# A change to a kernel

A Trainium2 kernel in raw Bass. Each change is traced through the code before it is run; then its result is given, and at the end why.

## The inputs

From the reference program:

~~~python
kernel_name = 'mk_sandwich_d2_jaxref_r8_45d5af'
~~~

The reference program's inputs, by name, type and shape:

~~~text
L0_attn_x: float32 [1, 2048, 256]
L0_attn_W_d_q: float32 [85, 256]
L0_attn_b_d_q: float32 [85]
L0_attn_q_norm_g: float32 [85]
L0_attn_q_norm_b: float32 [85]
L0_attn_W_u_q: float32 [256, 85]
L0_attn_b_u_q: float32 [256]
L0_attn_W_d_kv: float32 [136, 256]
L0_attn_b_d_kv: float32 [136]
L0_attn_kv_norm_g: float32 [128]
L0_attn_kv_norm_b: float32 [128]
L0_attn_W_u_kv: float32 [384, 128]
L0_attn_b_u_kv: float32 [384]
L0_attn_W_o: float32 [256, 256]
L0_attn_b_o: float32 [256]
L0_ffn_w_gate: int8 [256, 1024]
L0_ffn_w_up: int8 [256, 1024]
L0_ffn_w_down: int8 [1024, 256]
L0_ffn_s_gate: float32 [1024]
L0_ffn_s_up: float32 [1024]
L0_ffn_s_down: float32 [256]
L1_attn_w_qkv: float32 [768, 256]
L1_attn_b_qkv: float32 [768]
L1_attn_w_out: float32 [256, 256]
L1_attn_b_out: float32 [256]
L1_ffn_w_gate: int8 [256, 1024]
L1_ffn_w_up: int8 [256, 1024]
L1_ffn_w_down: int8 [1024, 256]
L1_ffn_s_gate: float32 [1024]
L1_ffn_s_up: float32 [1024]
L1_ffn_s_down: float32 [256]
~~~

## The kernel

This version passes the check below. Parts that the changes do not touch are left out, as marked.

~~~python
from contextlib import ExitStack
from collections import namedtuple
import numpy as np
import concourse.bass as bass
from concourse import mybir
ALU = mybir.AluOpType
ACT = mybir.ActivationFunctionType
AX = mybir.AxisListType
F32 = mybir.dt.float32
BF16 = mybir.dt.bfloat16
F16 = mybir.dt.float16
I8 = mybir.dt.int8
P = 128
T = 2048
C = 256
NT = T // P
KC = C // P
H = 16
DH = C // H
DQ = C // 3
DKV = C // 2
DN = DH // 2
DR = DH // 2
INTER = 1024
NI = INTER // P
EPS = 1e-5
CH = 512
NCH = T // CH
TPC = CH // P
HG = 4
NG = H // HG
# ... lines 32 to 40 stand in the diff
VW = DH + 1
MASKED = -3.0e38
SCALE = 1.0 / DH ** 0.5
COLS = {"q_g": 0, "q_b": 1, "kv_g": 2, "kv_b": 3, "b_uq": 4, "b_uq_swap": 6, "b_kn": 8, "b_kr": 9,
        "b_qk1": 10, "s_gate": (14, 30), "s_up": (22, 38),
        "cos": 46, "sin": 48}
NCOLS = 50
ROWS = {"b_down": (0, DQ + DKV), "b_v": ((213, 256), (725, 256)), "b_o": ((469, 256), (981, 256)),
# ... lines 49 to 51 left out
RING = 3
SLOTS = 3
PE_LAT, SEM_NS, DVE_NS, LOAD_NS = 160, 80, 70, 20000
STEP_ORDER = [(g, Q) for g in range(NG) for Q in (range(NCH) if g % 2 == 0 else reversed(range(NCH)))]
LEAD, LEAD_REST = 280, 4
Step = namedtuple("Step", "kind n g Q h r c kt off first last hp ring k j sel", defaults=(None,) * 14)
def plan_attention():
    steps = STEP_ORDER
    n_steps = len(steps)
    s_units = [(n, h, r, c) for n, (_, Q) in enumerate(steps) for h in range(HG) for r in range(TPC)
               for c in range(Q + 1)]
    kts = [list(range(TPC * Q, TPC * Q + TPC)) + list(range(TPC * Q)) for _, Q in steps]
    t_list = [(n, i, kt, hp) for n in range(n_steps) for i, kt in enumerate(kts[n]) for hp in range(2)]
# ... lines 65 to 75 left out
    while yt < n_steps:
# ... lines 77 to 88 left out
        if pi < len(pv_list) and pi in exp_end:
            n, i, kt = pv_list[pi]
            if i > 0 or n == 0 or n - 1 in evac:
                cand.append((4.5, max(exp_end[pi], v_free if i == 0 else 0), "PV"))
        if ti < len(t_list):
            n, i, kt, hp = t_list[ti]
# ... lines 95 to 97 left out
        _, ready, kind = min(ready_now) if ready_now else min(cand, key=lambda x: (x[1], x[0]))
        pe = max(pe, ready)
        if kind == "S":
            n, h, r, c = s_units[si]
            g, Q = steps[n]
# ... lines 103 to 115 left out
        elif kind == "MT":
            g, Q = steps[mt]
# ... lines 118 to 124 left out
        elif kind == "YT":
            g, Q = steps[yt]
# ... lines 127 to 132 left out
        elif kind == "T":
            n, i, kt, hp = t_list[ti]
            g, Q = steps[n]
            diag = kt >= TPC * Q
            off = P * (kt - TPC * Q) if diag else 0
# ... lines 138 to 153 left out
        else:
            n, i, kt = pv_list[pi]
            g, Q = steps[n]
            diag = kt >= TPC * Q
            off = P * (kt - TPC * Q) if diag else 0
            sel_used += diag
            pe += 4 * (CH - off) / 2.4 * 1.08
            last = i == len(kts[n]) - 1
            order.append(Step("PV", n, g, Q, kt=kt, off=off, first=i == 0, last=last, j=pi,
# ... lines 163 to 168 left out
def build_program(nc, D, out):
    STEPS, ORDER = plan_attention()
    NSTEP = len(STEPS)
    RING_N = sum(1 for o in ORDER if o.ring is not None)
    T_N = sum(1 for o in ORDER if o.kind == "T")
    PV_N = sum(1 for o in ORDER if o.kind == "PV")
    SEL_N = max(o.sel for o in ORDER if o.kind == "PV" and o.sel is not None)
# ... lines 176 to 182 stand in the diff
        def sem(name):
# ... lines 184 to 194 stand in the diff
        cols = sb("cols", [P, NCOLS], F32)
        rows = sb("rows", [P, NROWS], F32)
        ident = sb("ident", [P, P], F32)
        zeros = sb("zeros", [1, P], BF16)
        ident_bf = sb("ident_bf", [P, P], BF16)
        causal = sb("causal", [P, CH], F32)
        rem = sb("rem", [P, 2, CH], F32)
        parts = sb("parts", [P, PB, 3, CH], BF16)
        y_chunk = sb("y_chunk", [P, 2, CH], F32)
        m_tile = sb("m_tile", [P, 2, HG * TPC, NCH], F32)
        neg_max = sb("neg_max", [P, 2, HG * TPC], F32)
        m_rem = sb("m_rem", [P, 2, HG * TPC], F32)
        m_parts = sb("m_parts", [P, 2, P], BF16)
        m_rows = sb("m_rows", [NM * HG * TPC, 2, P], BF16)
        recip = sb("recip", [P, TPC, HG], F32)
        stats = sb("stats", [P, NT, 2, 6], F32)
        mv = sb("mv", [P, NT, 2, 2], F32)
        std = sb("std", [P, NT, 2], F32)
        rstd = sb("rstd", [P, NT, 2], F32)
        eps = sb("eps", [P, 1], F32)
        ps = ctx.enter_context(nc.psum_tensor("ps", [P, 8, 512], F32))
# ... lines 216 to 233 stand in the diff
        w_down = w_attn[:, 0:KC * 213].rearrange("p (k c) -> p k c", k=KC)
        w_kr = w_attn[:, 426:682].rearrange("p (k c) -> p k c", k=KC)
        w_uq = w_attn[0:DQ, 682:938]
        w_uq_swap = w_attn[0:DQ, 938:1194]
        w_kn = w_attn[:, 1194:1322]
        w_v0 = w_attn[:, 1322:1578]
        w_qkv = w_attn[:, 0:KC * 3 * C].rearrange("p (k c) -> p k c", k=KC)
# ... lines 241 to 243 left out
        w_dn = w_ffn[:, 2 * KC * INTER:].rearrange("p (k c) -> p k c", k=NI)
        psT = ps[:, 0:4, :].rearrange("p (b h) q -> p b h q", b=2)
        RING0, PV_BANK = 4, 7
# ... lines 247 to 249 left out
        def row(name, layer=None):
            a, n = ROWS[name] if layer is None else ROWS[name][layer]
            return rows[:, a:a + n]
        ident_in = sem("ident_in")
        consts_in = sem("consts_in")
        rows_in = sem("rows_in")
        x_in = [sem(f"x_in{i}") for i in range(4)]
        w_in = [sem(f"w_in{L}") for L in range(2)]
        wraw_in = [sem(f"wraw_in{L}") for L in range(2)]
        wffn_done = [sem(f"wffn_done{L}") for L in range(2)]
        setup_done = sem("setup_done")
        ones_in = sem("ones_in")
        out_stored = sem("out_stored")
        def Sems(stage, *names):
            return namedtuple(stage, names)(*[sem(f"{stage}_{n}") for n in names])
        TURN_IN = ("stats_done", "std_done", "rstd_done", "normed", "added")
        TURN_OUT = ("stats2", "var2", "std2", "rstd2", "xhat", "tpose", "moved_a", "moved_v")
        turn = [Sems(f"turn{k}", *(TURN_IN if k > 0 else ()), *(TURN_OUT if k < 4 else ())) for k in range(5)]
        SPLIT = ("u_ps", "hi", "rem", "mid", "lo", "v_ps", "v_sb")
# ... lines 269 to 278 stand in the diff
        ffn = [Sems(f"ffn{L}", "gu_ps", "gate", "fuse", "rem", "lo", "down", "evac", "st") for L in range(2)]
        UNITS = [
            [(kind, 0, c) for c in range(NCH) for kind in ("kr", "q", "kn")] + [("q", 1, c) for c in range(NCH)],
            [("qk", m, c) for c in range(NCH) for m in (0, 2)] + [("qk", m, c) for c in range(NCH) for m in (1, 3)],
        ]
# ... lines 284 to 289 stand in the diff
            n = VU // (NU - EARLY[L])
            return range((u - EARLY[L]) * n, (u - EARLY[L] + 1) * n)
        def unit_dram(L, u):
# ... lines 293 to 304 stand in the diff
                      3: [("down", 3)], 4: [("c", 1), ("z", 2)], 7: [("c", 2), ("z", 3)], 10: [("c", 3)]}
        ACT_BEFORE = {0: [("sqrt", 0), ("sqrt", 1)], 1: [("c", 0), ("sqrt", 2)], 3: [("sqrt", 3)], 4: [("c", 1)],
                      7: [("c", 2)], 10: [("c", 3)]}
        def unit_bias(L, u):
            kind, m, c = UNITS[L][u]
            return {"kr": col("b_kr"), "q": col("b_uq", at=m), "kn": col("b_kn"), "qk": col("b_qk1", at=m)}[kind]
        def before(L, plan, u):
            return plan.get(u, []) if L == 0 else []
# ... lines 313 to 320 stand in the diff
            xin = D["x"].rearrange("(i p) c -> p i c", p=P)
# ... lines 322 to 366 stand in the diff
                             X[:, 4 * g:4 * g + 4, :]).then_inc(out_stored, 16)
            sp.wait_ge(out_stored, 64)
        @block.gpsimd
        def _(pool):
            def load_weights(L):
                if L == 0:
                    pool.dma_start(w_down, D["w_down"]).then_inc(w_in[0], 16)
                    pool.dma_start(w_kr, D["w_kr"]).then_inc(w_in[0], 16)
                    pool.dma_start(w_uq, D["w_uq"]).then_inc(w_in[0], 16)
                    pool.dma_start(w_uq_swap, D["w_uq_swap"]).then_inc(w_in[0], 16)
                    pool.dma_start(w_kn, D["w_kn"]).then_inc(w_in[0], 16)
                    pool.dma_start(w_v0, D["w_v0"]).then_inc(w_in[0], 16)
                else:
                    pool.wait_ge(oproj[0].o_ps, NT // 2)
                    pool.dma_start(w_qkv, D["w_qkv"]).then_inc(w_in[1], 16)
                pool.dma_start(w_o, D["w_o"][L]).then_inc(w_in[L], 16)
            def load_ffn(L):
                if L == 1:
                    pool.wait_ge(wffn_done[0], 3)
                raw = w_raw[:].bitcast(mybir.dt.int32).rearrange("p (s c) -> p s c", s=3)
                for s, name in enumerate(("w_gate", "w_up", "w_dn")):
                    pool.dma_start(raw[:, s, :], D[name][L]).then_inc(wraw_in[L], 16)
            pool.wait_ge(x_in[1], 16)
            pool.dma_start(rows[:], D["rows"].broadcast_to([P, NROWS])).then_inc(rows_in, 16)
# ... lines 391 to 398 stand in the diff
                                        ALU.subtract).then_inc(proj[L].lo, 1)
# ... lines 400 to 421 stand in the diff
                        mp = m_parts[:, o.n % 2, 0:NM * HG * TPC].rearrange("p (h s r) -> p s h r", s=NM, h=HG)
                        c0 = 4 * (L * NSTEP + o.n)
                        pool.wait_ge(s.negmax, L * NSTEP + o.n + 1)
                        if o.n >= 2:
                            pool.wait_ge(s.ring_filled, L * RING_N + MT_RING[o.n - 2] + 1)
                        nc.gpsimd.tensor_copy(mp[:, 0, :, :], nm).then_inc(s.mparts, 1)
                        pool.wait_ge(s.mparts, c0 + 1)
                        nc.gpsimd.tensor_tensor(mr, nm, mp[:, 0, :, :], ALU.subtract).then_inc(s.mparts, 1)
                        pool.wait_ge(s.mparts, c0 + 2)
                        nc.gpsimd.tensor_copy(mp[:, 1, :, :], mr).then_inc(s.mparts, 1)
                        pool.wait_ge(s.mparts, c0 + 3)
                        nc.gpsimd.tensor_tensor(mp[:, 2, :, :], mr, mp[:, 1, :, :], ALU.subtract).then_inc(s.mparts, 1)
# ... lines 434 to 441 stand in the diff
                        pool.wait_ge(s.exp_done, L * T_N + o.k + 1)
                        blk = probs[:, o.j % SLOTS, :, o.off:o.off + P]
# ... lines 444 to 452 stand in the diff
                    load_weights(1)
                for u in range(NCH * NI):
                    c, i = divmod(u, NI)
                    pool.wait_ge(ffn[L].rem, u + 1)
                    if u >= 3:
                        pool.wait_ge(ffn[L].down, u - 2)
                    nc.gpsimd.tensor_tensor(flo_r[:, u % 3, :], frem_r[:, u % 3, :], frem_hi[:, u % 3, :],
                                            ALU.subtract).then_inc(ffn[L].lo, 1)
                    if i in (4, 5) and c > 0:
                        for t in range(2):
# ... lines 463 to 468 stand in the diff
                act.wait_ge(turn[k].stats_done, TPC * (b + 1))
                nc.scalar.activation(std[:, TPC * b:TPC * (b + 1), 0], mv[:, TPC * b:TPC * (b + 1), 0, 1], ACT.Sqrt,
                                     bias=eps[:]).then_inc(turn[k].std_done, 1)
            def sqrt_residual(k, b):
                act.wait_ge(turn[k].stats2, TPC * (b + 1))
                nc.scalar.activation(std[:, TPC * b:TPC * (b + 1), 1], mv[:, TPC * b:TPC * (b + 1), 1, 1], ACT.Sqrt,
                                     bias=eps[:]).then_inc(turn[k].std2, 1)
            def move_transposed(k, b):
                for u in range(2 * b, 2 * b + 2):
                    act.wait_ge(turn[k].tpose, u + 1)
                    src = ps[:, t_bank(k, u), :].rearrange("p (k t) -> p k t", k=KC)
                    if k % 2 == 0:
                        nc.scalar.copy(XT[:, :, u * 2 * P:(u + 1) * 2 * P], src).then_inc(turn[k].moved_a, 1)
                    else:
                        nc.scalar.copy(x16[:, 0, :, u * 2 * P:(u + 1) * 2 * P], src).then_inc(turn[k].moved_a, 1)
            def convert_ffn(L):
                act.wait_ge(wraw_in[L], 48)
                if L == 1:
                    act.wait_ge(ffn[0].down, NCH * NI)
# ... lines 488 to 490 left out
            def split_hi(L, u):
                act.wait_ge(proj[L].u_ps, u + 1)
                if u >= PB:
                    act.wait_ge(parts_stored[L][u % PB], 16 * (u // PB))
                nc.scalar.activation(parts[:, u % PB, 0, :], ps[:, u % 4, :], ACT.Identity,
                                     bias=unit_bias(L, u)).then_inc(proj[L].hi, 1)
            def split_mid(L, u):
                act.wait_ge(proj[L].rem, u + 1)
                nc.scalar.copy(parts[:, u % PB, 1, :], rem[:, u % 2, :]).then_inc(proj[L].mid, 1)
            act.dma_start(ident[:], D["ident"]).then_inc(ident_in, 16)
            act.dma_start(cols[:], D["cols"]).then_inc(consts_in, 16)
            act.dma_start(ident_bf[:], D["ident_bf"]).then_inc(consts_in, 16)
            act.dma_start(causal[:], D["causal"]).then_inc(consts_in, 16)
            act.wait_ge(setup_done, 4)
            act.wait_ge(consts_in, 48)
            for L in range(2):
# ... lines 507 to 534 left out
                for o in ORDER:
                    if o.kind == "T":
                        act.wait_ge(s.t_filled, L * T_N + o.k + 1)
                        if o.j >= SLOTS:
                            act.wait_ge(s.pv_done, L * PV_N + o.j - SLOTS + 1)
                        nc.scalar.activation(probs[:, o.j % SLOTS, 2 * o.hp:2 * o.hp + 2, o.off:CH],
                                             psT[:, o.k % 2, :, o.off:CH], ACT.Exp, scale=SCALE).then_inc(s.exp_done, 1)
                    if o.kind == "PV" and o.last:
                        act.wait_ge(s.pv_done, L * PV_N + o.j + 1)
                        if o.n >= 2:
                            act.wait_ge(s.ring_filled, L * RING_N + YT_RING[o.n - 2] + 1)
                        nc.scalar.copy(y_chunk[:, o.n % 2, :], ps[:, PV_BANK, :]).then_inc(s.y_evac, 1)
# ... lines 547 to 586 left out
        def _(dve):
            def stats_of(tiles, b, which, after, done, ready=None):
# ... lines 589 to 593 left out
                for i in batch:
                    dve.wait_ge(after, i + 1)
                    nc.vector.bn_aggr(mv[:, i, which, :], stats[:, i, which, :]).then_inc(done, 1)
# ... lines 597 to 609 left out
            def add_last(k):
                for i in range(TPC * (NCH - 1), NT):
# ... lines 612 to 614 left out
                    nc.vector.tensor_tensor(X[:, i, :], X[:, i, :], A[:, i, :], ALU.add).then_inc(turn[k].added, 1)
            def normalize_residual(k, b):
                tn = turn[k]
                bs = slice(TPC * b, TPC * (b + 1))
# ... lines 619 to 624 left out
            def low_parts(k, b):
                for u in range(2 * b, 2 * b + 2):
                    dve.wait_ge(turn[k].moved_a, u + 1)
                    sl = slice(u * 2 * P, (u + 1) * 2 * P)
                    nc.vector.tensor_tensor(x16[:, 1, :, sl], ps[:, t_bank(k, u), :].rearrange("p (k t) -> p k t", k=KC),
                                            x16[:, 0, :, sl], ALU.subtract).then_inc(turn[k].moved_v, 1)
            def unit_rem(L, u):
                p = proj[L]
                dve.wait_ge(p.hi, u + 1)
                if u >= 2:
                    dve.wait_ge(p.lo, u - 1)
                nc.vector.scalar_tensor_tensor(rem[:, u % 2, :], ps[:, u % 4, :], unit_bias(L, u), parts[:, u % PB, 0, :],
                                               ALU.add, ALU.subtract).then_inc(p.rem, 1)
# ... lines 638 to 645 stand in the diff
            nc.vector.memset(zeros[:], 0.0).then_inc(setup_done, 1)
            nc.vector.memset(ps[:, PV_BANK, :], 0.0).then_inc(setup_done, 1)
            for L in range(2):
                p = proj[L]
                if L == 0:
                    for b in range(NCH):
# ... lines 652 to 654 left out
                else:
                    normalize_residual(2, NCH - 2)
                    normalize_branch(2, NCH - 1)
                    add_last(2)
                    stats_residual(2, NCH - 1)
                normalize_residual(2 * L, NCH - 1)
                if L == 0:
# ... lines 662 to 664 left out
                    for a, r in ((w_uq, rotary[0:DQ, 0:C]), (w_uq_swap, rotary[0:DQ, C:2 * C])):
# ... lines 666 to 669 left out
                    nc.vector.tensor_tensor(w_uq, w_uq, w_uq_swap, ALU.add).then_inc(p.rot, 1)
# ... lines 671 to 673 left out
                    dve.wait_ge(turn[0].tpose, NT // 2)
                    halves = tuple(enumerate((slice(0, DQ), slice(DQ, DQ + DKV))))
                    def chunk_down(c):
                        first, end = TPC * c, TPC * (c + 1)
                        for i in range(first, end + 2):
                            if i < end:
                                dve.wait_ge(p.down_ps, i + 1)
                                nc.vector.tensor_tensor(c_down[:, i, :], ps[:, 4 + i % 2, 0:DQ + DKV], row("b_down"),
                                                        ALU.add).then_inc(p.down_sb, 1)
# ... lines 683 to 699 left out
                    def chunk_ckv(c):
                        dve.wait_ge(p.zt_ps, c + 1)
                        nc.vector.tensor_scalar(ckv_t[:, c * CH:(c + 1) * CH], ps[:, 7, :], col("kv_g"),
                                                col("kv_b"), ALU.mult, ALU.add).then_inc(p.zkv_sb, 1)
# ... lines 704 to 711 left out
                for o in ORDER:
                    if o.kind == "S":
                        n = CH if o.c < o.Q else P * (o.r + 1)
                        if o.h == o.r == o.c == 0 and o.n >= 2:
                            dve.wait_ge(s.negmax, L * NSTEP + o.n - 1)
# ... lines 717 to 724 left out
                        if o.last:
                            dve.wait_ge(s.ring_free, base + o.ring + 1)
                            if o.n >= 2:
                                dve.wait_ge(s.mparts, 4 * (L * NSTEP + o.n - 1))
                            nc.vector.tensor_reduce(neg_max[:, o.n % 2, :], m_tile[:, o.n % 2, :, 0:o.Q + 1], AX.X,
                                                    ALU.max, negate=True).then_inc(s.negmax, 1)
                    if o.kind == "MT":
                        dve.wait_ge(s.ring_filled, base + o.ring + 1)
                        if o.n >= 2:
                            dve.wait_ge(mrows_in[o.n % 2], L * MROWS_N + 16 * HG * (o.n // 2))
                        src = ps[0:NM * HG * TPC, RING0 + o.ring % RING, 0:P // 2].bitcast(BF16)
                        nc.vector.tensor_copy(m_rows[:, o.n % 2, :], src).then_inc(s.ring_free, 1)
                    if o.kind == "YT":
# ... lines 738 to 741 left out
                        nc.vector.reciprocal(recip[:], y4[:, :, :, DH]).then_inc(s.rcp, 1)
                        dve.wait_ge(s.rcp, L * NSTEP + o.n + 1)
                        dst = Y[:, TPC * o.Q:TPC * (o.Q + 1), o.g * HG * DH:(o.g + 1) * HG * DH]
                        nc.vector.tensor_tensor(dst.rearrange("p r (h d) -> p r h d", h=HG), y4[:, :, :, 0:DH],
                                                recip[:].rearrange("p r (h o) -> p r h o", o=1)
                                                .broadcast_to([P, TPC, HG, DH]), ALU.mult).then_inc(s.ring_free, 1)
                q = oproj[L]
                k1, k2 = 1 + 2 * L, 2 + 2 * L
                def o_value(b):
                    for i in range(TPC * b, TPC * (b + 1)):
                        if i % 2 == 0:
                            dve.wait_ge(q.o_ps, i // 2 + 1)
                        nc.vector.tensor_tensor(A[:, i, :], ps[:, 2 + i // 2 % 2, i % 2 * C:(i % 2 + 1) * C],
                                                row("b_o", L), ALU.add).then_inc(q.o_sb, 1)
# ... lines 756 to 768 left out
                def down_out(c):
                    dve.wait_ge(f.down, NI * (c + 1))
# ... lines 771 to 775 left out
                for u in range(NCH * NI):
                    c, i = divmod(u, NI)
                    dve.wait_ge(f.gate, u + 1)
                    if u >= 3:
                        dve.wait_ge(f.down, u - 2)
                    nc.vector.scalar_tensor_tensor(fuse_r[:, u % 3, :], ps[:, 2 + u % 2, :], col("s_up", layer=L, at=i),
                                                   gate_r[:, u % 2, :], ALU.mult, ALU.mult).then_inc(f.fuse, 1)
# ... lines 783 to 803 left out
        def _(pe):
            def transpose_batch(k, b):
                for u in range(2 * b, 2 * b + 2):
                    if k % 2 == 1 and u >= 2:
                        pe.wait_ge(turn[k].moved_v, u - 1)
                    for t in range(2):
                        i = 2 * u + t
                        pe.wait_ge(turn[k].xhat, i + 1)
                        for kc in range(KC):
                            ins = pe.transpose(ps[:, t_bank(k, u), kc * 2 * P + t * P:kc * 2 * P + (t + 1) * P],
                                               A[:, i, kc * P:(kc + 1) * P], ident[:])
                    ins.then_inc(turn[k].tpose, 1)
            def mm(o, a, b, first, last):
                return pe.matmul(o, a, b, start=first, stop=last)
            def unit_products(L, u):
# ... lines 819 to 824 left out
                if kind == "kr":
                    for kc in range(KC):
                        ins = mm(ps[:, b, :], w_kr[:, kc, :], XT[:, kc, cs], kc == 0, kc == KC - 1)
                elif kind == "q":
                    pe.wait_ge(p.zq_sb, c + 1)
                    pe.wait_ge(p.rot, 6)
                    ins = mm(ps[:, b, :], w_uq[:, m * P:(m + 1) * P], cq_t[0:DQ, cs], True, True)
                elif kind == "kn":
                    pe.wait_ge(p.zkv_sb, c + 1)
                    ins = mm(ps[:, b, :], w_kn, ckv_t[:, cs], True, True)
                else:
                    for kc in range(KC):
                        ins = mm(ps[:, b, :], w_qkv[:, kc, m * P:(m + 1) * P], XT[:, kc, cs], kc == 0, kc == KC - 1)
                ins.then_inc(p.u_ps, 1)
            def v_products(L, v):
                p = proj[L]
                if L == 0 and v == 0:
                    pe.wait_ge(p.zkv_sb, NCH)
                if v >= 2:
                    pe.wait_ge(p.v_sb, v - 1)
                for t in range(2):
                    ts = slice((2 * v + t) * P, (2 * v + t + 1) * P)
                    o = ps[:, 6 + v % 2, t * C:(t + 1) * C]
                    if L == 0:
                        if v < 2:
                            pe.wait_ge(p.zq_sb, NCH)
                        ins = mm(o, ckv_t[:, ts], w_v0, True, True)
                    else:
                        for kc in range(KC):
                            ins = mm(o, XT[:, kc, ts], w_qkv[:, kc, 2 * C:3 * C], kc == 0, kc == KC - 1)
                ins.then_inc(p.v_ps, 1)
            pe.wait_ge(ident_in, 16)
            pe.wait_ge(setup_done, 4)
            for L in range(2):
# ... lines 859 to 862 left out
                if L == 0:
                    pe.wait_ge(turn[0].moved_a, NT // 2)
                def chunk_tensor(what, c):
                    p = proj[0]
                    for i in range(TPC * c, TPC * (c + 1)):
                        if what == "down":
                            if i >= 2:
                                pe.wait_ge(p.down_sb, i - 1)
                            for kc in range(KC):
                                ins = mm(ps[:, 4 + i % 2, 0:DQ + DKV], XT[:, kc, i * P:(i + 1) * P], w_down[:, kc, :],
                                         kc == 0, kc == KC - 1)
                            ins.then_inc(p.down_ps, 1)
                        else:
# ... lines 876 to 880 left out
                            pe.transpose(ps[0:DQ, 6, t * P:(t + 1) * P], c_down[:, i, 0:DQ], ident[:])
                            ins = pe.transpose(ps[:, 7, t * P:(t + 1) * P], c_down[:, i, DQ:DQ + DKV], ident[:])
                    if what == "zt":
                        ins.then_inc(p.zt_ps, 1)
                for u in range(NU):
                    for what, c in before(L, PE_BEFORE, u):
                        chunk_tensor(what, c)
                    if L == 1 and u in (0, 2, 4):
                        pe.wait_ge(turn[2].moved_a, 4 if u == 0 else 2 * (u // 2 + 1))
                        if u == 4:
                            pe.wait_ge(f.evac, NT)
                            transpose_batch(2, NCH - 1)
                            pe.wait_ge(turn[2].moved_a, NT // 2)
                    unit_products(L, u)
                    for v in v_after(L, u):
# ... lines 896 to 919 stand in the diff
                        pe.transpose(ps[:, RING0 + o.ring % RING, 0:P // 2].bitcast(BF16),
                                     m_parts[:, o.n % 2, :], ident_bf[:]).then_inc(s.ring_filled, 1)
                    if o.kind == "T":
                        if o.n not in stepped:
                            stepped.add(o.n)
                            pe.wait_ge(mrows_in[o.n % 2], L * MROWS_N + 16 * HG * (o.n // 2 + 1))
                        if o.k >= 2:
                            pe.wait_ge(s.exp_done, L * T_N + o.k - 1)
# ... lines 928 to 949 stand in the diff
                        pe.wait_ge(s.y_evac, L * NSTEP + o.n + 1)
                        for r in range(TPC):
                            ins = pe.transpose(ps[:, RING0 + o.ring % RING, r * P:(r + 1) * P],
                                               y_chunk[:, o.n % 2, r * P:(r + 1) * P], ident[:])
                        ins.then_inc(s.ring_filled, 1)
                pe.wait_ge(s.ring_free, (L + 1) * RING_N)
                pe.wait_ge(s.exp_done, (L + 1) * T_N)
                q = oproj[L]
                def o_transpose(u):
                    if u >= 2:
                        pe.wait_ge(q.yt_sb, u - 1)
                    for t in range(2):
                        for kc in range(KC):
                            ins = pe.transpose(ps[:, u % 2, (2 * t + kc) * P:(2 * t + kc + 1) * P],
                                               Y[:, 2 * u + t, kc * P:(kc + 1) * P], ident[:])
                    ins.then_inc(q.yt_ps, 1)
                o_transpose(0)
                for u in range(NT // 2):
                    if u + 1 < NT // 2:
# ... lines 969 to 972 left out
                    for t in range(2):
                        for kc in range(KC):
                            ins = mm(ps[:, 2 + u % 2, t * C:(t + 1) * C], y_t[:, u % 2, 2 * t + kc, :], w_o[:, kc, :],
                                     kc == 0, kc == KC - 1)
                    ins.then_inc(q.o_ps, 1)
# ... lines 978 to 981 left out
                def down(u):
# ... lines 983 to 989 left out
                    for t in range(TPC):
                        for k, part in enumerate((fuse_hi, frem_hi, flo_r)):
                            ins = mm(ps[:, 4 + t // 2, t % 2 * C:(t % 2 + 1) * C], part[:, u % 3, t * P:(t + 1) * P],
                                     w_dn[:, i, :], False, i == NI - 1 and k == 2 and t % 2 == 1)
                    ins.then_inc(f.down, 1)
                for u in range(NCH * NI):
# ... lines 996 to 1000 left out
                    for w, bank in ((w_gate, u % 2), (w_up, 2 + u % 2)):
                        for kc in range(KC):
                            for k in range(2):
                                ins = mm(ps[:, bank, :], w[:, kc, i * P:(i + 1) * P],
                                         x16[:, k, kc, c * CH:(c + 1) * CH], kc == 0 and k == 0,
                                         kc == KC - 1 and k == 1)
                    ins.then_inc(f.gu_ps, 1)
# ... lines 1008 to 1013 left out
                pe.wait_ge(f.fuse, NCH * NI)
def kernel(**inputs):
# ... lines 1016 to 1025 left out
    cos_row = np.concatenate([np.ones((H, DN), np.float32), cos, cos], axis=1).reshape(-1)
    sin_row = np.concatenate([np.zeros((H, DN), np.float32), sin, -sin], axis=1).reshape(-1)
    def tiles(a):
        return np.ascontiguousarray(a.reshape(-1, P, a.shape[1]).transpose(1, 0, 2))
    u_kv = w["L0_attn_W_u_kv"].reshape(H, DN + DH, DKV)
    b_ukv = w["L0_attn_b_u_kv"].reshape(H, DN + DH)
    cols = np.zeros((P, NCOLS), np.float32)
    cols[:DQ, 0], cols[:DQ, 1] = w["L0_attn_q_norm_g"], w["L0_attn_q_norm_b"]
    cols[:, 2], cols[:, 3] = w["L0_attn_kv_norm_g"], w["L0_attn_kv_norm_b"]
    cols[:, 4:6] = w["L0_attn_b_u_q"][by_row].reshape(2, P).T
    cols[:, 6:8] = w["L0_attn_b_u_q"][swap][by_row].reshape(2, P).T
    cols[:, 8] = b_ukv[:, :DN].T.reshape(-1)
    cols[:, 9] = np.repeat(w["L0_attn_b_d_kv"][DKV:], H)
    cos_row, sin_row = cos_row[by_row], sin_row[by_row]
    cols[:, 46:48], cols[:, 48:50] = cos_row.reshape(2, P).T, sin_row.reshape(2, P).T
    cols[:, 10:14] = w["L1_attn_b_qkv"][:2 * C].reshape(2, C)[:, by_row].reshape(4, P).T
    for L in range(2):
        cols[:, COLS["s_gate"][L]:COLS["s_gate"][L] + NI] = w[f"L{L}_ffn_s_gate"].reshape(NI, P).T
        cols[:, COLS["s_up"][L]:COLS["s_up"][L] + NI] = w[f"L{L}_ffn_s_up"].reshape(NI, P).T
    rows = np.concatenate([w["L0_attn_b_d_q"], w["L0_attn_b_d_kv"][:DKV], b_ukv[:, DN:].reshape(-1), w["L0_attn_b_o"],
                           w["L1_attn_b_qkv"][2 * C:], w["L1_attn_b_out"], w["L0_ffn_s_down"],
                           w["L1_ffn_s_down"]]).reshape(1, NROWS)
    bf = mybir.dt.np(BF16)
# ... lines 1049 to 1055 stand in the diff
        "w_uq": np.ascontiguousarray(w["L0_attn_W_u_q"][by_row].T),
        "w_uq_swap": np.ascontiguousarray(w["L0_attn_W_u_q"][swap][by_row].T),
        "w_kn": np.ascontiguousarray(u_kv[:, :DN].transpose(1, 0, 2).reshape(H * DN, DKV).T),
        "w_v0": np.ascontiguousarray(u_kv[:, DN:].reshape(H * DH, DKV).T),
        "w_qkv": tiles(w["L1_attn_w_qkv"][np.concatenate([by_row, C + by_row, np.arange(2 * C, 3 * C)])].T),
        "w_o": np.stack([tiles(w["L0_attn_W_o"].T), tiles(w["L1_attn_w_out"].T)]),
    }
    for name, key in (("w_gate", "w_gate"), ("w_up", "w_up"), ("w_dn", "w_down")):
        arrays[name] = np.stack([tiles(w[f"L{L}_ffn_{key}"]).reshape(P, -1) for L in range(2)]).view(np.int32)
# ... lines 1065 to 1072 stand in the diff
    got = run_bass_kernel_spmd(nc, [{f"in_{k}": v for k, v in arrays.items()}], core_ids=[0])
    return got.results[0]["out_dram"].reshape(1, T, C)
~~~

## The check

Each version is built for the chip and then run in the instruction-level simulator with its race detector on. The run must end, and the outputs must be finite and agree with the reference within bounds. A version can fail by a data race, a semaphore race, a deadlock, NaN or inf, wrong values, a read of memory that it has not written, or a refusal by the build. The simulator fills memory that was never written with NaN and refuses most reads of bytes that still belong to an earlier tile. The race detector takes semaphore waits and drains, with what follows from them, as order. Queue order serves between TensorE's matmuls and transposes, except in the row-tile case below; on another engine it does not order a compute instruction's write after an earlier compute instruction's read, whatever the distance. It also counts as data races, when nothing orders them, two engines on one PSUM bank and 32-partition quadrant, reads included; two matmuls from different row tiles of one tiling mode into one bank and quadrant; and two Pool instructions in which different Q7 cores both read or both write the same 16 partitions, the cores being counted from each operand's start partition. A wait on an engine's compute instruction covers its earlier compute instructions. Most reads of SBUF or PSUM bytes last written under another tensor's name are refused, padding included.

## Change 1, to the kernel above

~~~diff
--- before.py
+++ after.py
@@ -32,9 +32,6 @@
 Q_PARTS = (0, 0, 0, 1, 1, 2)
 K_PARTS = (0, 1, 2, 0, 1, 0)
 STACK_RUNS = ((0, 3), (3, 2), (5, 1))
-HALF = 2
-TH = T // HALF
-CPH = NCH // HALF
 NSTACK = DH * len(Q_PARTS)
 NM = 3
 KROWS = NSTACK + NM
@@ -176,7 +173,6 @@
     MT_RING = {o.n: o.ring for o in ORDER if o.kind == "MT"}
     YT_RING = {o.n: o.ring for o in ORDER if o.kind == "YT"}
     LAST_T = {o.g: o.k for o in ORDER if o.kind == "T"}
-    LAST_PV = {o.g: o.j for o in ORDER if o.kind == "PV"}
     with ExitStack() as ctx:
         def sb(name, shape, dt):
             return ctx.enter_context(nc.sbuf_tensor(name, shape, dt))
@@ -184,11 +180,10 @@
             return ctx.enter_context(nc.semaphore(name))
         X = sb("X", [P, NT, C], F32)
         region_a = sb("region_a", [P, NT * C], F32)
-        region_v = sb("region_v", [P, NT * C], F32)
-        region_vst = sb("region_vst", [P, 2 * NT * HG * VW], F32)
+        v_all = sb("v_all", [P, NT, H, VW], F32)
         region_p = sb("region_p", [P, SLOTS * HG * CH], F32)
-        q_stack = sb("q_stack", [P, 2, HALF, HG, TH], BF16)
-        k_stack = sb("k_stack", [P, 2, HALF, HG, TH], BF16)
+        q_stack = sb("q_stack", [P, 2, NCH, HG, CH], BF16)
+        k_stack = sb("k_stack", [P, 2, NCH, HG, CH], BF16)
         w_attn = sb("w_attn", [P, 2090], F32)
         w_ffn = sb("w_ffn", [P, 3 * KC * INTER], BF16)
         w_raw = sb("w_raw", [P, 3 * KC * INTER], I8)
@@ -216,18 +211,17 @@
         XT = region_a[:].rearrange("p (k t) -> p k t", k=KC)
         Y = region_a[:].rearrange("p (i c) -> p i c", i=NT)
         x16 = region_a[:].bitcast(F16).rearrange("p (s k t) -> p s k t", s=2, k=KC)
-        V = region_v[:].rearrange("p (i c) -> p i c", i=NT)
-        v_stage = region_vst[:].rearrange("p (b i h w) -> p b i h w", b=2, i=NT, h=HG)
         probs = region_p[:].rearrange("p (s h q) -> p s h q", s=SLOTS, h=HG)
         A = region_p[:, 0:NT * C].rearrange("p (i c) -> p i c", i=NT)
         c_down = region_p[:, 0:NT * (DQ + DKV)].rearrange("p (i c) -> p i c", i=NT)
-        q_flat = q_stack[:].rearrange("p b s h t -> p (b s h t)").bitcast(F32)
+        q_flat = q_stack[:].rearrange("p b c h t -> p (b c h t)").bitcast(F32)
+        ffn_flat = k_stack[:].rearrange("p b c h t -> p (b c h t)").bitcast(F32)[:, 2 * T:4 * T]
         cq_t, ckv_t = (q_flat[:, i * T:(i + 1) * T] for i in (2, 3))
         y_t = q_flat[:, 0:2 * CH].rearrange("p (b k t) -> p b k t", b=2, k=KC * 2)
-        gate_r = region_v[:, 0:2 * CH].rearrange("p (s t) -> p s t", s=2)
-        fuse_r = region_v[:, 2 * CH:5 * CH].rearrange("p (s t) -> p s t", s=3)
-        frem_r = region_v[:, 5 * CH:8 * CH].rearrange("p (s t) -> p s t", s=3)
-        flo_r = region_vst[:, 0:3 * CH // 2].bitcast(BF16).rearrange("p (s t) -> p s t", s=3)
+        gate_r = ffn_flat[:, 0:2 * CH].rearrange("p (s t) -> p s t", s=2)
+        fuse_r = ffn_flat[:, 2 * CH:5 * CH].rearrange("p (s t) -> p s t", s=3)
+        frem_r = ffn_flat[:, 5 * CH:8 * CH].rearrange("p (s t) -> p s t", s=3)
+        flo_r = y_chunk[:].rearrange("p b q -> p (b q)")[:, 0:3 * CH // 2].bitcast(BF16).rearrange("p (s t) -> p s t", s=3)
         fuse_hi = fuse_r.bitcast(BF16).rearrange("p s (t two) -> p s t two", two=2)[:, :, :, 1]
         frem_hi = frem_r.bitcast(BF16).rearrange("p s (t two) -> p s t two", two=2)[:, :, :, 1]
         rotary = y_chunk[:].rearrange("p b q -> p (b q)")[:, 0:2 * C]
@@ -269,10 +263,10 @@
         proj = [Sems("proj0", *SPLIT, "rot", "down_ps", "down_sb", "stat", "var", "std", "rstd", "z", "zt_ps", "zq_sb",
                      "zkv_sb"), Sems("proj1", *SPLIT)]
         parts_stored = [[sem(f"parts_stored{L}{b}") for b in range(PB)] for L in range(2)]
-        stack_in = [[sem(f"stack{L}{b}") for b in range(2)] for L in range(2)]
-        stack_half = [sem(f"stack_half{L}") for L in range(2)]
+        stack_in = [sem(f"stack_in{c}") for c in range(NCH)]
+        STACK_N = 16 * 2 * len(STACK_RUNS)
         s = Sems("att", "ring_filled", "ring_free", "negmax", "mparts", "t_filled", "exp_done", "selected",
-                 "pv_done", "y_evac", "rcp", "v_staged", "v_ones")
+                 "pv_done", "y_evac", "rcp", "v_ones")
         mrows_in = [sem(f"mrows_in{i}") for i in range(2)]
         MROWS_N = 16 * HG * (NSTEP // 2)
         oproj = [Sems(f"oproj{L}", "yt_ps", "yt_sb", "o_ps", "o_sb", "st") for L in range(2)]
@@ -284,6 +278,7 @@
         NU = 16
         VU = NT // 2
         EARLY = (12, 8)
+        CHUNK_UNITS = (3, 2)
         def v_after(L, u):
             if u < EARLY[L]:
                 return range(0)
@@ -293,12 +288,10 @@
             kind, m, c = UNITS[L][u]
             if kind == "qk":
                 kind, m = ("q", m) if m < 2 else ("k", m - 2)
-            half, ts = c // CPH, slice(c % CPH * CH, (c % CPH + 1) * CH)
             if kind in ("kn", "kr"):
                 d = slice(0, DN) if kind == "kn" else slice(DN, DH)
-                return D["k_parts0"][half, :, d, :, ts].rearrange("s d h t -> (d h) s t")
-            return D["q_parts" if kind == "q" else "k_parts1"][m, half, :, :, :, ts].rearrange("s d h t -> (d h) s t")
-        KPH = NT // HALF
+                return D["k_parts0"][c, :, d, :, :].rearrange("s d h t -> (d h) s t")
+            return D["q_parts" if kind == "q" else "k_parts1"][m, c, :, :, :, :].rearrange("s d h t -> (d h) s t")
         PE_BEFORE = {0: [("down", 0), ("down", 1)], 1: [("down", 2), ("zt", 0)], 3: [("down", 3)], 4: [("zt", 1)],
                      7: [("zt", 2)], 10: [("zt", 3)]}
         DVE_BEFORE = {0: [("down", 0), ("down", 1), ("z", 0)], 1: [("down", 2), ("c", 0), ("z", 1)],
@@ -313,8 +306,6 @@
         XHAT_AT = (4, 3, 3, NI)
         def t_bank(k, u):
             return (0, 1, 2, 3, 6, 7, 4, 5)[u] if k % 2 == 0 else 6 + u % 2
-        def q_at(o):
-            return o.Q % CPH * CH
         block = ctx.enter_context(nc.Block())
         @block.sync
         def _(sp):
@@ -322,45 +313,41 @@
             for g in range(4):
                 sp.dma_start(X[:, 4 * g:4 * g + 4, :], xin[:, 4 * g:4 * g + 4, :]).then_inc(x_in[g], 16)
             for L in range(2):
-                def stack_dmas(g, halves=range(HALF)):
-                    dmas = []
+                def load_stacks(g, c):
                     h0 = g % 2 * HG
-                    for half in halves:
-                        for first, n in STACK_RUNS:
-                            rows_ = slice(first * DH, (first + n) * DH)
-                            part = Q_PARTS[first]
-                            src = D["q_parts"][g // 2, half, part:part + 1, :, h0:h0 + HG, :]
-                            dmas.append((q_stack[rows_, g % 2, half, :, :].rearrange("p h t -> p (h t)"),
-                                         src.rearrange("s d h t -> s d (h t)").broadcast_to([n, DH, HG * TH])))
-                            src = (D["k_parts0"][half, 0:n, :, g * HG:(g + 1) * HG, :] if L == 0 else
-                                   D["k_parts1"][g // 2, half, 0:n, :, h0:h0 + HG, :])
-                            dmas.append((k_stack[rows_, g % 2, half, :, :].rearrange("p h t -> p (h t)"),
-                                         src.rearrange("s d h t -> s d (h t)")))
-                    return dmas
-                def load(b, dma, done=None):
-                    sp.dma_start(dma[0], dma[1]).then_inc(done or stack_in[L][b], 16)
+                    for first, n in STACK_RUNS:
+                        rows_ = slice(first * DH, (first + n) * DH)
+                        part = Q_PARTS[first]
+                        src = D["q_parts"][g // 2, c, part:part + 1, :, h0:h0 + HG, :]
+                        sp.dma_start(q_stack[rows_, g % 2, c, :, :].rearrange("p h t -> p (h t)"),
+                                     src.rearrange("s d h t -> s d (h t)").broadcast_to([n, DH, HG * CH])
+                                     ).then_inc(stack_in[c], 16)
+                        src = (D["k_parts0"][c, 0:n, :, g * HG:(g + 1) * HG, :] if L == 0 else
+                               D["k_parts1"][g // 2, c, 0:n, :, h0:h0 + HG, :])
+                        sp.dma_start(k_stack[rows_, g % 2, c, :, :].rearrange("p h t -> p (h t)"),
+                                     src.rearrange("s d h t -> s d (h t)")).then_inc(stack_in[c], 16)
                 def parts_complete(n):
                     for b in range(PB):
                         sp.wait_ge(parts_stored[L][b], 16 * ((n - b + PB - 1) // PB))
                 for u in range(NU):
                     sp.wait_ge(proj[L].lo, u + 1)
                     sp.dma_start(unit_dram(L, u), parts[:, u % PB, :, :]).then_inc(parts_stored[L][u % PB], 16)
-                    for half in range(HALF):
-                        n = EARLY[L] * (half + 1) // HALF
-                        if u == n + 1:
-                            parts_complete(n)
-                            for dma in stack_dmas(0, (half,)):
-                                load(0, dma, stack_half[L] if half == 0 else None)
+                    for c in range(NCH):
+                        if u == CHUNK_UNITS[L] * (c + 1) + 1:
+                            parts_complete(u - 1)
+                            load_stacks(0, c)
                 parts_complete(NU)
                 if L == 0:
                     sp.wait_ge(proj[L].v_ps, VU)
-                queue = [(1, dma) for dma in stack_dmas(1)]
-                for o in ORDER:
-                    if o.kind == "T" and o.k == LAST_T[o.g] and o.g + 2 < NG:
-                        sp.wait_ge(s.t_filled, L * T_N + o.k + 1)
-                        queue = [(o.g % 2, dma) for dma in stack_dmas(o.g + 2)]
-                    elif queue and o.kind == "T":
-                        load(*queue.pop(0))
+                else:
+                    sp.wait_ge(ffn[0].down, NCH * NI)
+                sp.wait_ge(s.t_filled, L * T_N + 1)
+                for c in range(NCH):
+                    load_stacks(1, c)
+                for g in range(2, NG):
+                    sp.wait_ge(s.t_filled, L * T_N + LAST_T[g - 2] + 1)
+                    for c in range(NCH):
+                        load_stacks(g, c)
             for g in range(4):
                 sp.wait_ge(turn[4].added, 4 * g + 4)
                 sp.dma_start(out.rearrange("(i p) c -> p i c", p=P)[:, 4 * g:4 * g + 4, :],
@@ -391,8 +378,12 @@
             pool.dma_start(rotary, D["rotary"].broadcast_to([P, 2 * C])).then_inc(rows_in, 16)
             load_weights(0)
             load_ffn(0)
-            pool.dma_start(k_stack[NSTACK:KROWS, :, :, :, :].rearrange("m b s h t -> m (b s h t)"),
-                           D["ones"].broadcast_to([NM, 2 * HG * T])).then_inc(ones_in, 16)
+            def load_ones(b):
+                pool.dma_start(k_stack[NSTACK:KROWS, b, :, :, :].rearrange("m c h t -> m (c h t)"),
+                               D["ones"].broadcast_to([NM, HG * T])).then_inc(ones_in, 16)
+            load_ones(0)
+            load_ones(1)
+            nc.gpsimd.memset(v_all[:, :, :, DH:VW], 1.0).then_inc(s.v_ones, 1)
             def split_lo(L, u):
                 pool.wait_ge(proj[L].mid, u + 1)
                 nc.gpsimd.tensor_tensor(parts[:, u % PB, 2, :], rem[:, u % 2, :], parts[:, u % PB, 1, :],
@@ -400,22 +391,9 @@
             def add_residual(k, i):
                 pool.wait_ge(turn[k].normed, i + 1)
                 nc.gpsimd.tensor_tensor(X[:, i, :], X[:, i, :], A[:, i, :], ALU.add).then_inc(turn[k].added, 1)
-            def stage_ones(L):
-                nc.gpsimd.memset(v_stage[:, :, :, :, DH:VW], 1.0).then_inc(s.v_ones, 1)
             for L in range(2):
-                if L == 0:
-                    stage_ones(0)
                 for u in range(NU):
                     split_lo(L, u)
-                pool.wait_ge(proj[L].v_sb, VU)
-                if L == 1:
-                    stage_ones(1)
-                def stage_values(g):
-                    nc.gpsimd.tensor_copy(v_stage[:, g % 2, :, :, 0:DH],
-                                          V[:, :, g * HG * DH:(g + 1) * HG * DH].rearrange("p i (h d) -> p i h d", h=HG)
-                                          ).then_inc(s.v_staged, 1)
-                stage_values(0)
-                stage_values(1)
                 for o in ORDER:
                     if o.kind == "S" and o.last:
                         nm, mr = (m[:, o.n % 2, :].rearrange("p (h r) -> p h r", h=HG) for m in (neg_max, m_rem))
@@ -434,8 +412,7 @@
                     if o.kind == "MT":
                         pool.wait_ge(s.ring_free, L * RING_N + o.ring + 1)
                         for h in range(HG):
-                            dst = q_stack[NSTACK:KROWS, o.g % 2, o.Q // CPH, h, q_at(o):q_at(o) + CH].rearrange(
-                                "m (r t) -> m r t", r=TPC)
+                            dst = q_stack[NSTACK:KROWS, o.g % 2, o.Q, h, :].rearrange("m (r t) -> m r t", r=TPC)
                             src = m_rows[h * NM * TPC:(h + 1) * NM * TPC, o.n % 2, :]
                             pool.dma_start(dst, src).then_inc(mrows_in[o.n % 2], 16)
                     if o.kind == "T" and o.first and o.hp == 1:
@@ -444,9 +421,6 @@
                         nc.gpsimd.affine_select(out=blk, in_=blk, compare_op=ALU.is_ge, fill=0.0, base=0,
                                                 pattern=[[0, HG], [1, P]], channel_multiplier=-1
                                                 ).then_inc(s.selected, 1)
-                    if o.kind == "PV" and o.j == LAST_PV[o.g] and o.g + 2 < NG:
-                        pool.wait_ge(s.pv_done, L * PV_N + o.j + 1)
-                        stage_values(o.g + 2)
                 for i in range(NT):
                     add_residual(1 + 2 * L, i)
                 if L == 0:
@@ -463,6 +437,8 @@
                             add_residual(2 + 2 * L, TPC * (c - 1) + 2 * (i - 4) + t)
                 if L == 0:
                     load_ffn(1)
+                    pool.wait_ge(ffn[0].down, NCH * NI)
+                    load_ones(1)
         @block.scalar
         def _(act):
             def sqrt_branch(k, b):
@@ -638,8 +614,9 @@
             def v_value(L, v):
                 dve.wait_ge(proj[L].v_ps, v + 1)
                 for t in range(2):
-                    ins = nc.vector.tensor_tensor(V[:, 2 * v + t, :], ps[:, 6 + v % 2, t * C:(t + 1) * C],
-                                                  row("b_v", L), ALU.add)
+                    ins = nc.vector.tensor_tensor(
+                        v_all[:, 2 * v + t, :, 0:DH], ps[:, 6 + v % 2, t * C:(t + 1) * C].rearrange("p (h d) -> p h d", h=H),
+                        row("b_v", L).rearrange("p (h d) -> p h d", h=H), ALU.add)
                 ins.then_inc(proj[L].v_sb, 1)
             nc.vector.memset(m_parts[:], 0.0).then_inc(setup_done, 1)
             nc.vector.memset(eps[:], EPS).then_inc(setup_done, 1)
@@ -896,24 +873,26 @@
                         v_products(L, v)
                 if L == 0:
                     pe.wait_ge(consts_in, 48)
-                    pe.wait_ge(ones_in, 16)
+                    pe.wait_ge(ones_in, 32)
+                    pe.wait_ge(s.v_ones, 1)
+                else:
+                    pe.wait_ge(ones_in, 48)
                 pe.wait_ge(p.rem, NU)
                 pe.wait_ge(p.v_sb, VU)
                 seen = set()
-                n_half = 16 * 2 * len(STACK_RUNS)
-                pe.wait_ge(stack_half[L], n_half)
                 stepped = set()
                 for o in ORDER:
                     if o.ring is not None and o.ring >= RING:
                         pe.wait_ge(s.ring_free, L * RING_N + o.ring - RING + 1)
                     if o.kind == "S":
-                        if o.g not in seen and (o.g > 0 or o.Q >= NCH // 2):
-                            seen.add(o.g)
-                            pe.wait_ge(stack_in[L][o.g % 2], n_half * (HALF * (o.g // 2 + 1) - (o.g % 2 == 0)))
+                        for c in (o.Q, o.c):
+                            if (o.g, c) not in seen:
+                                seen.add((o.g, c))
+                                pe.wait_ge(stack_in[c], STACK_N * (L * NG + o.g + 1))
                         n = CH if o.c < o.Q else P * (o.r + 1)
                         bank = ps[:, RING0 + o.ring % RING, :]
-                        ins = mm(bank[:, 0:n], q_stack[0:NSTACK, o.g % 2, o.Q // CPH, o.h, q_at(o) + o.r * P:q_at(o) + (o.r + 1) * P],
-                                 k_stack[0:NSTACK, o.g % 2, o.c // CPH, o.h, o.c % CPH * CH:o.c % CPH * CH + n], True, True)
+                        ins = mm(bank[:, 0:n], q_stack[0:NSTACK, o.g % 2, o.Q, o.h, o.r * P:(o.r + 1) * P],
+                                 k_stack[0:NSTACK, o.g % 2, o.c, o.h, 0:n], True, True)
                         ins.then_inc(s.ring_filled, 1)
                     if o.kind == "MT":
                         pe.wait_ge(s.mparts, 4 * (L * NSTEP + o.n + 1))
@@ -928,22 +907,18 @@
                         for h in range(2):
                             hh = 2 * o.hp + h
                             ins = mm(psT[:, o.k % 2, h, o.off:CH],
-                                     k_stack[0:KROWS, o.g % 2, o.kt // KPH, hh, o.kt % KPH * P:(o.kt % KPH + 1) * P],
-                                     q_stack[0:KROWS, o.g % 2, o.Q // CPH, hh, q_at(o) + o.off:q_at(o) + CH], True, True)
+                                     k_stack[0:KROWS, o.g % 2, o.kt // TPC, hh, o.kt % TPC * P:(o.kt % TPC + 1) * P],
+                                     q_stack[0:KROWS, o.g % 2, o.Q, hh, o.off:CH], True, True)
                         ins.then_inc(s.t_filled, 1)
                     if o.kind == "PV":
                         if o.sel is not None:
                             pe.wait_ge(s.selected, L * SEL_N + o.sel)
                         else:
                             pe.wait_ge(s.exp_done, L * T_N + 2 * o.j + 2)
-                        if o.first:
-                            pe.wait_ge(s.v_staged, L * NG + o.g + 1)
-                            if o.n == 0:
-                                pe.wait_ge(s.v_ones, L + 1)
-                            if o.n > 0:
-                                pe.wait_ge(s.y_evac, L * NSTEP + o.n)
+                        if o.first and o.n > 0:
+                            pe.wait_ge(s.y_evac, L * NSTEP + o.n)
                         for h in range(HG):
-                            ins = mm(ps[32 * h:32 * h + VW, PV_BANK, o.off:CH], v_stage[:, o.g % 2, o.kt, h, :],
+                            ins = mm(ps[32 * h:32 * h + VW, PV_BANK, o.off:CH], v_all[:, o.kt, o.g * HG + h, :],
                                      probs[:, o.j % SLOTS, h, o.off:CH], o.first, o.last)
                         ins.then_inc(s.pv_done, 1)
                     if o.kind == "YT":
@@ -1049,7 +1024,7 @@
     arrays = {
         "x": w["L0_attn_x"].reshape(T, C),
         "cols": cols, "rows": rows, "rotary": np.concatenate([cos_row, sin_row]).reshape(1, 2 * C),
-        "ones": np.ones((1, 2 * HG * T), bf), "ident": np.eye(P, dtype=np.float32), "ident_bf": np.eye(P).astype(bf),
+        "ones": np.ones((1, HG * T), bf), "ident": np.eye(P, dtype=np.float32), "ident_bf": np.eye(P).astype(bf),
         "causal": np.concatenate([np.zeros((P, CH - P)), np.triu(np.full((P, P), MASKED), 1)], 1).astype(np.float32),
         "w_down": tiles(np.concatenate([w["L0_attn_W_d_q"], w["L0_attn_W_d_kv"][:DKV]]).T),
         "w_kr": tiles(np.repeat(w["L0_attn_W_d_kv"][DKV:], H, axis=0).T),
@@ -1065,8 +1040,8 @@
     nc = bacc.Bacc("TRN2", target_bir_lowering=False, num_devices=1)
     D = {k: nc.dram_tensor(f"in_{k}", v.shape, mybir.dt.from_np(v.dtype), kind="ExternalInput").ap()
          for k, v in arrays.items()}
-    for name, shape in (("q_parts", (2, HALF, 3, DH, H // 2, TH)), ("k_parts0", (HALF, 3, DH, H, TH)),
-                        ("k_parts1", (2, HALF, 3, DH, H // 2, TH))):
+    for name, shape in (("q_parts", (2, NCH, 3, DH, H // 2, CH)), ("k_parts0", (NCH, 3, DH, H, CH)),
+                        ("k_parts1", (2, NCH, 3, DH, H // 2, CH))):
         D[name] = nc.dram_tensor(name, shape, BF16, kind="Internal").ap()
     out = nc.dram_tensor("out_dram", (T, C), F32, kind="ExternalOutput").ap()
     build_program(nc, D, out)
~~~

### Trace

1. Hunks in order.
- Constants: HALF, TH, CPH go, LAST_PV goes.
- Buffers: region_v and region_vst become `v_all` [P,16,16,17]; q_stack and k_stack become [P,2,NCH,HG,CH].
- Views: gate_r, fuse_r, frem_r move into k_stack buffer 1 (`ffn_flat`), flo_r into y_chunk.
- Semaphores: `stack_in[c]`, one per chunk, replaces stack_in[L][b] and stack_half; v_staged goes.
- unit_dram and the DRAM parts become per chunk.
- sync: load_stacks(g, c), with new waits on parts_stored, t_filled and ffn[0].down.
- gpsimd: load_ones twice plus a third time, one memset of v_all, staging copies removed.
- vector: v_value writes v_all directly.
- tensor: new ones_in, v_ones and stack_in waits; S, T and PV operands re-indexed.
- host: shapes of ones and of the parts.

2. Sizes. v_all takes 16*16*17*4 = 17408 bytes per partition. region_v was 16384 and region_vst 2*16*4*17*4 = 8704, so 25088 bytes go. The stacks keep 2*4*4*512 = 16384 bf16 elements. Space shrinks.

3. Do the new views overlap live data? k_stack as F32 holds 8192 = 4T words, and `[:, 2 * T:4 * T]` is buffer 1. gate, fuse and frem take 8*512 = 4096 words, exactly buffer 1. In layer 0 the last attention reader is group 3's T. PE runs it before the output projection and FFN, and the FFN writers wait on PE's products, so they come later. Layer 1's buffer 1 loads wait `sp.wait_ge(ffn[0].down, NCH * NI)`, after the last reads of fuse and frem. Closed. flo_r needs 768 of y_chunk's 1024 words. Its first Pool write waits ffn.rem, downstream of every YT on PE. Layer 1's y_evac waits pv_done, after the last down in PE order. Closed.

4. Are the ones rows lost? The FFN writes all partitions of buffer 1, rows 96 to 98 included. Pool reloads with `load_ones(1)` after ffn[0].down reaches 32, and PE in layer 1 waits `pe.wait_ge(ones_in, 48)`. The first two DMAs give 32, awaited in layer 0, so 48 needs the third alone. Buffer 0 keeps its ones: y_t is in q_stack, not k_stack. Closed by the 48.

5. q_stack buffer 1 holds cq_t and ckv_t in layer 0. Group 1's load follows lo >= 16, hence all q units, and `proj[L].v_ps` >= VU, hence all V products. Closed. y_t is in buffer 0; layer 1 loads buffer 0 only after proj[1].lo, which follows the output projection.

6. Are chunk parts stored before they are loaded? Layer 0: u == 4 calls parts_complete(3), covering kr, q, kn of chunk 0; then u = 7, 10, 13. Layer 1: u = 3, 5, 7, 9, each covering a (0,c),(2,c) pair. Groups 0 and 1 use m = 0; m = 1 is needed from group 2 on, after parts_complete(16). A slot is refilled only after its previous store completed (`16 * (u // PB)`), so the counts are unambiguous. The store view `(d h) s t` merges because d's stride is the head count times CH. Closed.

7. V path. The 4-D operand `v_all[:, 2 * v + t, :, 0:DH]` is [P,16,16], and the PSUM view matches. VectorE has one PSUM input, which is legal. Ones sit in column 16, written by Pool on SBUF and awaited by `pe.wait_ge(s.v_ones, 1)`. v_value writes columns 0 to 15 only, so the ones survive into layer 1. PV reads [P,17] at head g*4+h. Layer 1's V writes follow PE's layer 1 V products, after every layer 0 PV. Closed.

8. S and T indices: Q=3, r=3 reads columns 384:512 of chunk 3; kt=15 gives chunk 3, offset 384. Both are in range.

9. Deadlock? Pool waits for ffn[0].down before layer 1's split_lo. PE issues all 32 down products before layer 1's units, and their flo_r inputs precede that wait on Pool. No cycle there. The new `sp.wait_ge(s.t_filled, L * T_N + 1)` would be circular only if ORDER placed a group 1 S before the first T. Formerly group 1's load had no such wait. The lines setting S against T by LEAD are left out, so a cycle is not shown.

10. Can different loads meet one wait on stack_in? load_stacks adds 6 * 16 = 96 = STACK_N to `stack_in[c]`. Group 0 takes chunk 3 to 96, group 1 to 192, and so on, on one semaphore for both buffers. PE waits `STACK_N * (L * NG + o.g + 1)`, so 96 for group 0. That wait is sound only if group 1's loads of that chunk cannot start before group 0's were awaited.

11. What holds group 1's load back? Sync waits for lo, parts, v_ps and the first T. It never waits on stack_in. The first T is step 0, group 0, Q = 0, whose S products touch chunk 0 only. PE's wait on stack_in[3] stands before the first S of step 3, after 16 + 32 + 48 = 96 units. T of step 0 needs only step 0's 16 units, its row maxima and their DMA. With a three-bank ring paced by VectorE, the planner's `min(ready_now)`, or the earliest candidate, plausibly takes that T before unit 96.

12. If so, group 0's six chunk 3 DMAs can be in flight while six more on the same semaphore are issued. Value 96 can then come from a mixture, and the wait for group 0 proves nothing. The Trainium skill's DMA page says exactly this: two DMAs in flight on one semaphore let a later one's early engine completions fill the count, and completion is not FIFO per issuing engine. Long elapsed time is not an order.

13. The same question recurs for group 3. Its loads wait for LAST_T[1], the last T of step 7. Group 2 runs Q upward, so stack_in[3] >= 288 is awaited only at step 11, four steps ahead. Unless S leads by at least 96 units there, 288 is again reachable by two sets. Group 2 after LAST_T[0] is milder: group 1 runs Q downward, so step 4 awaits all four chunks early. The removed design had one semaphore per layer and buffer, with `stack_half[L]` for group 0's first half, refilled after the last T of that buffer's group.

14. Ranking: the shared per-chunk count (steps 10 to 13) is the main fault, met first in layer 0 at chunks 1 to 3. A cycle at the first T is the alternative if S leads into group 1. A pass needs the left-out planner to put all of group 0's chunk waits before the first T, and group 2's before step 7 ends. All buffer reuse closes. The forecast is a semaphore race on stack_in.

Verdict before the run: it fails with a semaphore race (chance of passing: 36 in 100).

### Result

The version failed with a semaphore race.

~~~text
SemaphoreRace: PE (I-8842) waits for semaphore $205 stack_in2 >= 96, which can be met by SP (I-105) (incremented it to 16), SP (I-106) (incremented it to 32), SP (I-107) (incremented it to 48), SP (I-108) (incremented it to 64), SP (I-109) (incremented it to 80), SP (I-110) (incremented it to 96) and also by SP (I-151) (incremented it to 112), SP (I-152) (incremented it to 128), SP (I-153) (incremented it to 144), SP (I-154) (incremented it to 160), SP (I-155) (incremented it to 176), SP (I-156) (incremented it to 192): on hardware the wait may pass after either.
~~~

## Trying a fix

Steps 10 to 12 found it: `stack_in2 >= 96` is group 0's wait, met by I-105 to I-110; I-151 to I-156 are group 1's loads. Each buffer needs its own count. Step 13's groups 2 and 3 share the slip; the same split cures both.

~~~diff
--- before.py
+++ after.py
@@ -264,6 +264,8 @@
                      "zkv_sb"), Sems("proj1", *SPLIT)]
         parts_stored = [[sem(f"parts_stored{L}{b}") for b in range(PB)] for L in range(2)]
-        stack_in = [sem(f"stack_in{c}") for c in range(NCH)]
+        stack_in = [sem(f"stack_in{c}") for c in range(NCH + 2)]
         STACK_N = 16 * 2 * len(STACK_RUNS)
+        def stack_sem(L, g, c):
+            return stack_in[c if g % 2 == 0 else NCH + L]
         s = Sems("att", "ring_filled", "ring_free", "negmax", "mparts", "t_filled", "exp_done", "selected",
                  "pv_done", "y_evac", "rcp", "v_ones")
@@ -322,9 +324,9 @@
                         sp.dma_start(q_stack[rows_, g % 2, c, :, :].rearrange("p h t -> p (h t)"),
                                      src.rearrange("s d h t -> s d (h t)").broadcast_to([n, DH, HG * CH])
-                                     ).then_inc(stack_in[c], 16)
+                                     ).then_inc(stack_sem(L, g, c), 16)
                         src = (D["k_parts0"][c, 0:n, :, g * HG:(g + 1) * HG, :] if L == 0 else
                                D["k_parts1"][g // 2, c, 0:n, :, h0:h0 + HG, :])
                         sp.dma_start(k_stack[rows_, g % 2, c, :, :].rearrange("p h t -> p (h t)"),
-                                     src.rearrange("s d h t -> s d (h t)")).then_inc(stack_in[c], 16)
+                                     src.rearrange("s d h t -> s d (h t)")).then_inc(stack_sem(L, g, c), 16)
                 def parts_complete(n):
                     for b in range(PB):
@@ -889,5 +891,7 @@
                             if (o.g, c) not in seen:
                                 seen.add((o.g, c))
-                                pe.wait_ge(stack_in[c], STACK_N * (L * NG + o.g + 1))
+                                turns = o.g // 2 + 1
+                                pe.wait_ge(stack_sem(L, o.g, c),
+                                           STACK_N * (L * (NG // 2) + turns if o.g % 2 == 0 else NCH * turns))
                         n = CH if o.c < o.Q else P * (o.r + 1)
                         bank = ps[:, RING0 + o.ring % RING, :]
~~~

Buffer 0 keeps one semaphore per chunk; buffer 1 gets one per layer, since its groups start at Q = 3 and need every chunk at once. Each refill waits for `LAST_T[g - 2]`, behind PE's waits for the older group, and layer 1 starts behind layer 0's attention. The highest counts are 384 and 768. Six semaphores replace the original stacks' six. The main risk is another fault hidden so far, such as an ordering in a left-out line. Chance of passing: 81 in 100.

The patched version passed the check.

The run confirms the split: the race is gone, in the simulator, and not run on a chip. The patch cures the fault but adds more order than needed. Group 1's and group 3's first S now waits for all four chunks, though it reads chunks 3 and 0 only, so per-chunk overlap is given up there. "Step 13's groups 2 and 3 share the slip" holds for the shared count; a race there rests on left-out planner lines and no run showed one.

## Why change 1 failed

The deciding rule is on the Trainium skill's DMA page: a wait must not be one that two in-flight groups of DMAs on one semaphore can both meet. The protection before the change was `stack_in[L][b]`, with `stack_half[L]` for group 0's first half. Group 1 counted on another semaphore, and a buffer was refilled only after the last T of its older group.

The trace in hindsight. The forecast was right, and steps 10 and 12 decided it. Step 7 mislabels its operand: `v_all[:, 2 * v + t, :, 0:DH]` has three dimensions, not four.

Step 11 worked chunk 3, at 96 units; the message names chunk 2, so the first T precedes step 2's first S, at 48 units. Step 11 rested on a guess about the left-out planner lines, which the message settles. Step 9's possible cycle at the first T is settled too: the patched version keeps that wait and runs to the end. Step 9's order of the down products rested partly on left-out lines.

Step 13's case, group 3 against group 2 on 288, is not shown by the message, which names one wait only. In the patched version it cannot arise, since those groups count on different semaphores.

To carry over. When a change lets two sets of DMAs count on one semaphore, check for each wait that counts only the earlier set that the later set is ordered after the wait, or after the completions that the wait counts. A trigger tied to an earlier consumer, such as the first T, does not by itself show either.
